# A change to a kernel

A Trainium2 kernel in Tile. Each change is traced through the code before it is run; then its result is given, and at the end why.

## The reference

~~~python
import numpy as np
import jax
import jax.numpy as jnp
def _softmax(x, axis=-1):
    return jax.nn.softmax(x, axis=axis)
def _gelu(x):
    return jax.nn.gelu(x, approximate=True)
def _silu(x):
    return jax.nn.silu(x)
def _sigmoid(x):
    return jax.nn.sigmoid(x)
def _layernorm(x, axis=-1, eps=1e-05):
    m = jnp.mean(x, axis=axis, keepdims=True)
    v = jnp.var(x, axis=axis, keepdims=True)
    return (x - m) / jnp.sqrt(v + eps)
def _scatter_add(tgt, idx, src, axis=0):
    return tgt.at[idx].add(src)
def _segment_sum(src, seg, n):
    return jax.ops.segment_sum(src, seg, n)
kernel_name = 'mk_sandwich_d1_jaxref_r8_67650f'
def setup_inputs(seed: int=0):
    np.random.seed(seed)
    _w = jnp.asarray
    def _L0_attn_setup():
        import jax, jax.numpy as jnp
        import numpy as np
        B, T, C = (4, 512, 256)
        key = jax.random.key(seed)
        k0, k1, k2, k3 = jax.random.split(key, 4)
        s = 0.02
        x = jax.random.normal(k0, (B, T, C), jnp.float32)
        W_act = jax.random.normal(k1, (C, 2 * C), jnp.float32) * s
        W_val = jax.random.normal(k2, (C, C), jnp.float32) * s
        W_rec = jax.random.normal(k3, (C, 2 * C), jnp.float32) * s
        return {'x': x, 'W_act': W_act, 'W_val': W_val, 'W_rec': W_rec}
    _L0_attn_in = _L0_attn_setup()
    def _L0_ffn_setup():
        import jax, jax.numpy as jnp
        import numpy as np
        B, S, H = (2, 64, 256)
        E, I, K = (64, 176, 6)
        NS = 2
        SH_I = I * NS
        key = jax.random.key(seed)
        ks = jax.random.split(key, 6)
        s = 0.02
        return {'hidden_states': jax.random.normal(ks[0], (B, S, H), jnp.float32), 'gate_w': jax.random.normal(ks[1], (E, H), jnp.float32) * s, 'experts_w1': jax.random.normal(ks[2], (E, I, H), jnp.float32) * s, 'experts_w2': jax.random.normal(ks[3], (E, H, I), jnp.float32) * s, 'shared_gate_up': jax.random.normal(ks[4], (2 * SH_I, H), jnp.float32) * s, 'shared_down': jax.random.normal(ks[5], (H, SH_I), jnp.float32) * s}
    _L0_ffn_in = _L0_ffn_setup()
    _d = {'L0_attn_x': _L0_attn_in['x'], 'L0_attn_W_act': _L0_attn_in['W_act'], 'L0_attn_W_val': _L0_attn_in['W_val'], 'L0_attn_W_rec': _L0_attn_in['W_rec'], 'L0_ffn_gate_w': _L0_ffn_in['gate_w'], 'L0_ffn_experts_w1': _L0_ffn_in['experts_w1'], 'L0_ffn_experts_w2': _L0_ffn_in['experts_w2'], 'L0_ffn_shared_gate_up': _L0_ffn_in['shared_gate_up'], 'L0_ffn_shared_down': _L0_ffn_in['shared_down']}
    _x0 = _d['L0_attn_x']
    _d['L0_attn_x'] = jax.random.normal(jax.random.fold_in(jax.random.key(seed), 1), (2, 512, 256), dtype=_x0.dtype)
    del _x0
    return _d
def reference(L0_attn_x, L0_attn_W_act, L0_attn_W_val, L0_attn_W_rec, L0_ffn_gate_w, L0_ffn_experts_w1, L0_ffn_experts_w2, L0_ffn_shared_gate_up, L0_ffn_shared_down):
    def _L0_attn_ref(x, W_act, W_val, W_rec):
        import jax, jax.numpy as jnp
        import numpy as np
        B, T, C = (4, 512, 256)
        Bx, Tx, Cx = x.shape
        shifted = jnp.concatenate([jnp.zeros_like(x[:, :1]), x[:, :-1]], axis=1)
        ct = jnp.concatenate([shifted, x], axis=-1)
        xv = jax.nn.sigmoid(jax.nn.relu(jnp.einsum('btk,ck->btc', ct, W_act)))
        z = xv.reshape(Bx, Tx, Cx // 2, 2)
        re, im = (z[..., 0], z[..., 1])
        mag = jnp.sqrt(re * re + im * im)
        m = jax.lax.cummax(mag, axis=1)
        re, im = (re / m, im / m)
        def cmul(a, b):
            ar, ai = a
            br, bi = b
            return (ar * br - ai * bi, ar * bi + ai * br)
        re_p, im_p = jax.lax.associative_scan(cmul, (re, im), axis=1)
        kv = jnp.stack([re_p, im_p], axis=-1).reshape(Bx, Tx, Cx)
        r = jax.nn.sigmoid(jax.nn.relu(jnp.einsum('btk,ck->btc', ct, W_rec)))
        return jnp.einsum('btk,ck->btc', kv, W_val) * r ** 4
    def _L0_ffn_ref(hidden_states, gate_w, experts_w1, experts_w2, shared_gate_up, shared_down):
        import jax, jax.numpy as jnp
        import numpy as np
        B, S, H = (2, 64, 256)
        E, I, K = (64, 176, 6)
        NS = 2
        SH_I = I * NS
        orig_shape = hidden_states.shape
        x = hidden_states.reshape(-1, orig_shape[-1])
        router_logits = x @ gate_w.T
        probs = jax.nn.softmax(router_logits, axis=-1)
        topk_w, topk_idx = jax.lax.top_k(probs, K)
        topk_w = topk_w / jnp.sum(topk_w, axis=-1, keepdims=True)
        combine = jnp.sum(jax.nn.one_hot(topk_idx, E, dtype=x.dtype) * topk_w[..., None], axis=1)
        h = jax.nn.silu(jnp.einsum('th,eih->tei', x, experts_w1))
        y = jnp.einsum('tei,ehi->teh', h, experts_w2)
        routed_out = jnp.einsum('teh,te->th', y, combine)
        gu = x @ shared_gate_up.T
        g, u = jnp.split(gu, 2, axis=-1)
        shared_out = jax.nn.silu(g) * u @ shared_down.T
        return (routed_out + shared_out).reshape(orig_shape)
    x = L0_attn_x
    x = x + _layernorm(_L0_attn_ref(_layernorm(x, axis=-1), L0_attn_W_act, L0_attn_W_val, L0_attn_W_rec), axis=-1)
    x = x + _layernorm(_L0_ffn_ref(_layernorm(x, axis=-1), L0_ffn_gate_w, L0_ffn_experts_w1, L0_ffn_experts_w2, L0_ffn_shared_gate_up, L0_ffn_shared_down), axis=-1)
    return x
_drawn_inputs = setup_inputs
def setup_inputs(seed=0):
    import zlib
    import numpy as np
    out = dict(_drawn_inputs(seed))
    spreads = {}
    factors = {}
    for name, (base, spread) in spreads.items():
        noise = np.random.default_rng([zlib.crc32(name.encode()), seed]).standard_normal(out[name].shape)
        drawn = base * np.exp(spread * noise) if base else spread * noise
        out[name] = jnp.asarray(drawn.astype(out[name].dtype))
    for name, factor in factors.items():
        out[name] = (out[name] * factor).astype(out[name].dtype)
    return out
~~~

## The kernel

This version passes the check below. Parts that the changes do not touch are left out, as marked.

~~~python
from contextlib import ExitStack
import concourse.bass as bass
import concourse.tile as tile
from concourse import mybir
from concourse.bass import ts
from concourse.masks import make_identity
from concourse._compat import with_exitstack
F32 = mybir.dt.float32
BF16 = mybir.dt.bfloat16
I32 = mybir.dt.int32
U32 = mybir.dt.uint32
AF = mybir.ActivationFunctionType
ALU = mybir.AluOpType
AX = mybir.AxisListType
P = 128
B, T, C = 2, 512, 256
NT = B * T
NTT = NT // P
TPB = T // P
KC = C // P
E, I, TOPK = 64, 176, 6
IB = I - P
SH = 352
EPS = 1e-5
SH_CHUNKS = [(0, 128), (128, 128), (256, 96)]
CAP = NT
NOV = NT * TOPK // P
FLOAT = 1
G = 2
NG = E // G
DEST = C + E
ROW = DEST + E
WROW = 2 * I + C
SEL = 131072.0
MAGIC = 12582912.0
NEG = -3.0e38
GONE = -3.3e38
FAR = 1048576.0
ORDERED = {mybir.EngineType.PE, mybir.EngineType.DVE, mybir.EngineType.Activation, mybir.EngineType.SP}
SYNC = mybir.DependencyInfo(mybir.DependencyClass.Sync, mybir.DependencyReason.DATA)
@with_exitstack
def block_kernel(ctx: ExitStack, tc, x, w_act, w_rec, w_val, gate, wa, wb, wb_one, sh_gu, sh_dn, out):
    nc = tc.nc
    const = ctx.enter_context(tc.tile_pool(name="const", bufs=1))
    data = ctx.enter_context(tc.tile_pool(name="data", bufs=1))
    stat = ctx.enter_context(tc.tile_pool(name="stat", bufs=4))
    FIRST, SECOND = 9, 3
    wpool = ctx.enter_context(tc.tile_pool(name="wpool", bufs=FIRST))
    dram = ctx.enter_context(tc.tile_pool(name="dram", bufs=1, space=bass.MemoryType.DRAM))
    ps = ctx.enter_context(tc.tile_pool(name="ps", bufs=7, space=bass.MemoryType.PSUM))
    mix_stack = ExitStack()
    work = mix_stack.enter_context(tc.tile_pool(name="work", bufs=2))
    mix = mix_stack.enter_context(tc.tile_pool(name="mix", bufs=1))
    x_sb = data.tile([P, NTT, C], F32, name="x_sb")
# ... lines 55 to 59 left out
    w_act_sb = mix.tile([P, 4, C], F32, name="w_act_sb")
    nc.sync.dma_start(w_act_sb, w_act.rearrange("(k p) c -> p k c", p=P))
    w_rec_sb = mix.tile([P, 4, C], F32, name="w_rec_sb")
    nc.sync.dma_start(w_rec_sb, w_rec.rearrange("(k p) c -> p k c", p=P))
    w_val_sb = mix.tile([P, 2, C], F32, name="w_val_sb")
    nc.sync.dma_start(w_val_sb, w_val.rearrange("r p c -> p r c"))
    gate_sb = const.tile([P, KC, E], F32, name="gate_sb")
    nc.sync.dma_start(gate_sb, gate.rearrange("(k p) e -> p k e", p=P))
    sh_gu_sb = const.tile([P, KC, 2 * SH], F32, name="sh_gu_sb")
    nc.sync.dma_start(sh_gu_sb, sh_gu.rearrange("(k p) j -> p k j", p=P))
    sh_dn_sb = const.tile([P, len(SH_CHUNKS), C], F32, name="sh_dn_sb")
# ... lines 71 to 73 left out
    def load_weights(g, pool):
        wa_sb = pool.tile([P, G, WROW], F32, tag="wa", name="wa_sb")
        nc.sync.dma_start(wa_sb, wa[g * G : (g + 1) * G].rearrange("g p r -> p g r"))
        wb_sb = pool.tile([G * IB, G, C], F32, tag="wb", name="wb_sb")
        nc.sync.dma_start(wb_sb, wb[g])
        weights[g] = (wa_sb, wb_sb)
    ident = const.tile([P, P], F32, name="ident")
    make_identity(nc, ident)
    eps_sb = const.tile([P, 1], F32, name="eps_sb")
    nc.gpsimd.memset(eps_sb, EPS)
    upper = const.tile([P, P], BF16, name="upper")
# ... lines 85 to 89 left out
    ones = const.tile([P, P], BF16, name="ones")
    nc.gpsimd.memset(ones, 1.0)
    big = const.tile([P, P], BF16, name="big")
# ... lines 93 to 97 left out
    iota_i = const.tile([P, P], I32, name="iota_i")
    nc.gpsimd.iota(iota_i, pattern=[[1, P]], base=0, channel_multiplier=0)
    iota_f = const.tile([P, P], F32, name="iota_f")
    nc.gpsimd.tensor_copy(iota_f, iota_i)
    part_i = const.tile([P, 1], I32, name="part_i")
    nc.gpsimd.iota(part_i, pattern=[[0, 1]], base=0, channel_multiplier=1)
    part_f = const.tile([P, 1], F32, name="part_f")
    nc.gpsimd.tensor_copy(part_f, part_i)
    where = const.tile([P, NTT, 2], BF16, name="where")
    nc.gpsimd.tensor_scalar(where[:, :, 0], iota_f[:, :NTT], 1.0, None, ALU.add)
    nc.gpsimd.tensor_copy(where[:, :, 1], part_f.to_broadcast([P, NTT]))
    ecap = const.tile([P, E], BF16, name="ecap")
    nc.gpsimd.memset(ecap, 0.0)
    nc.gpsimd.tensor_scalar(ecap[0:1, :], iota_f[0:1, :E], float(CAP), None, ALU.mult)
    blank = const.tile([P, ROW], F32, name="blank")
    nc.gpsimd.memset(blank[:, :DEST], 0.0)
    nc.gpsimd.iota(blank[:, DEST:].bitcast(I32), pattern=[[0, E]], base=int(FAR), channel_multiplier=0)
    xs_d = dram.tile([E * CAP, ROW], F32, name="xs_d")
    xs_v = xs_d.rearrange("(e r) c -> r e c", e=E)
    for e in range(0, E, 16):
        nc.sync.dma_start(xs_v[:P, e : e + 16, :], blank.unsqueeze(1).to_broadcast([P, 16, ROW]))
    tok_d = dram.tile([NT, ROW], F32, name="tok_d")
    tok_v = tok_d.rearrange("(i p) c -> p i c", p=P)
    for g in range(FIRST):
        load_weights(g, wpool)
    tok = data.tile([P, NTT, ROW], F32, name="tok")
    first_i = const.tile([P, NTT], I32, name="first_i")
# ... lines 125 to 131 left out
    first_f = const.tile([P, NTT], F32, name="first_f")
    nc.gpsimd.tensor_copy(first_f, first_i)
    y_d = dram.tile([NT * TOPK, C], F32, name="y_d")
    y_sh = data.tile([P, NTT, C], F32, name="y_sh")
    order = ExitStack()
    order.enter_context(tc.manual_schedule(engines=ORDERED))
    def inverse_root(var, n, tag):
        r = stat.tile([P, n], F32, tag=tag, name=tag)
        nc.scalar.activation(r, var, AF.Ln, bias=eps_sb)
        nc.scalar.activation(r, r, AF.Exp, scale=-0.5)
        return r
    def logs():
        nc.scalar.preload_act_table_set("natural_log_exp_and_others")
    def measured(src, mv):
        st = stat.tile([P, 6], F32, tag="st", name="st")
        nc.vector.bn_stats(st, src)
        nc.vector.bn_aggr(mv, st)
    xnT = mix.tile([P, KC, B, T + 1], F32, name="xnT")
    nc.gpsimd.memset(xnT[:, :, :, 0:1], 0.0)
    z = mix.tile([P, 2, B, T], F32, name="z")
    r4 = mix.tile([P, NTT, C], F32, name="r4")
    def first_norm(b):
        xn = work.tile([P, TPB, C], F32, tag="xn", name="xn", bufs=2)
        for i in range(0, TPB, 2):
            mv = stat.tile([P, 2, 2], F32, tag="mv", name="mv")
            for j in range(2):
                measured(x_sb[:, b * TPB + i + j, :], mv[:, j, :])
            rstd = inverse_root(mv[:, :, 1], 2, "rstd2")
            for j in range(2):
                nc.vector.tensor_scalar(
                    xn[:, i + j, :], x_sb[:, b * TPB + i + j, :], mv[:, j, 0:1], rstd[:, j : j + 1],
                    ALU.subtract, ALU.mult,
                )
        return xn
    H = T // 2
    def to_channels(b, u, xn):
        pt = ps.tile([P, KC, H], F32, tag="ps", name="pt")
        for k in range(KC):
            for i in range(H // P):
                nc.tensor.transpose(pt[:, k, ts(i, P)], xn[:, u * (H // P) + i, ts(k, P)], ident)
        nc.scalar.copy(xnT[:, :, b, 1 + u * H : 1 + (u + 1) * H], pt)
    sq = mix.tile([P, 2, NT], F32, name="sq")
    mm, t1 = sq[:, 0, :], sq[:, 1, :]
    cm = mix.tile([P, NT], F32, name="cm")
    rm = mix.tile([P, NT], F32, name="rm")
    def project_z(b, u):
        pz = ps.tile([P, 2, H], F32, tag="ps", name="pz")
        for ri in range(2):
            for kk in range(4):
                o = u * H + kk // KC
                nc.tensor.matmul(
                    pz[:, ri, :],
                    w_act_sb[:, kk, ts(ri, P)],
                    xnT[:, kk % KC, b, o : o + H],
                    start=(kk == 0),
                    stop=(kk == 3),
                )
        zu = z[:, :, b, ts(u, H)]
        nc.scalar.activation(zu, pz, AF.Sigmoid)
        nc.scalar.activation(sq[:, :, b * T + u * H : b * T + (u + 1) * H], zu, AF.Square)
    def project_r(b):
        for i in range(b * TPB, (b + 1) * TPB, 2):
            pr = ps.tile([P, 2, C], F32, tag="ps", name="pr")
            for j in range(2):
                t0 = ((i + j) % TPB) * P
                for kk in range(4):
                    o = t0 + kk // KC
                    nc.tensor.matmul(
                        pr[:, j, :],
                        xnT[:, kk % KC, b, o : o + P],
                        w_rec_sb[:, kk, :],
                        start=(kk == 0),
                        stop=(kk == 3),
                    )
            rr = r4[:, i : i + 2, :]
            nc.scalar.activation(rr, pr, AF.Sigmoid)
            nc.scalar.activation(rr, rr, AF.Square)
            nc.scalar.activation(rr, rr, AF.Square)
    def largest(b, u, n):
        lo = b * T + u * n
        s = slice(lo, lo + n)
        nc.vector.tensor_scalar(t1[:, s], t1[:, s], 0.25, None, ALU.max)
        nc.vector.scalar_tensor_tensor(mm[:, s], mm[:, s], 0.25, t1[:, s], ALU.max, ALU.add)
        yield
        nc.vector.tensor_tensor_scan(
            cm[:, s], mm[:, s], mm[:, s], cm[:, lo - 1 : lo] if u else 0.0, ALU.max, ALU.max
        )
        nc.scalar.activation(t1[:, s], cm[:, s], AF.Ln)
        nc.scalar.activation(rm[:, s], t1[:, s], AF.Exp, scale=-0.5)
        nc.scalar.activation(t1[:, s], rm[:, s], AF.Square)
        yield
    def divide(b, u, n):
        s = slice(b * T + u * n, b * T + (u + 1) * n)
        nc.vector.scalar_tensor_tensor(mm[:, s], t1[:, s], -0.5, cm[:, s], ALU.mult, ALU.mult)
        nc.vector.scalar_tensor_tensor(rm[:, s], mm[:, s], 1.5, rm[:, s], ALU.add, ALU.mult)
        yield
        zu = z[:, :, b, ts(u, n)]
        nc.vector.scalar_tensor_tensor(
            zu, zu, 0.5, rm[:, s].unsqueeze(1).to_broadcast([P, 2, n]), ALU.max, ALU.mult
        )
        yield
    def times(dst, low):
        shape = list(dst.shape)
        m = mix.tile([P, 2 * T], F32, tag="m", name="m", bufs=2)
        size = 1
        for d in shape[2:]:
            size *= d
        halves = []
        for u in range(2):
            h = m[:, u * T : u * T + 2 * size]
            if len(shape) == 3:
                h = h.rearrange("p (r n) -> p r n", r=2)
            else:
                h = h.rearrange("p (r n h) -> p r n h", r=2, n=shape[2])
            nc.vector.tensor_mul(h, dst, low[:, u : u + 1].to_broadcast(shape))
            halves.append(h)
        yield
        nc.vector.tensor_sub(dst[:, 0], halves[0][:, 0], halves[1][:, 1])
        nc.vector.tensor_add(dst[:, 1], halves[0][:, 1], halves[1][:, 0])
        yield
    LEVELS = 3
    def ups(b, u, n):
        for k in range(LEVELS):
            h = 1 << k
            v = z[:, :, b, ts(u, n)].rearrange("p r (n w) -> p r n w", w=2 * h)
            yield from times(v[:, :, :, 2 * h - 1], v[:, :, :, h - 1])
    def across(b):
        ends = z[:, :, b, :].rearrange("p r (n w) -> p r n w", w=1 << LEVELS)[:, :, :, (1 << LEVELS) - 1]
        for k in range(T.bit_length() - 1 - LEVELS):
            h = 1 << k
            v = ends.rearrange("p r (n w h) -> p r n w h", w=2, h=h)
            yield from times(v[:, :, :, 1, :], v[:, :, :, 0, h - 1 : h])
    def downs(b):
        for k in reversed(range(LEVELS)):
            h = 1 << k
            v = z[:, :, b, :].rearrange("p r (n w) -> p r n w", w=2 * h)
            yield from times(v[:, :, 1:, h - 1], v[:, :, :-1, 2 * h - 1])
    def chain(*parts):
        for part in parts:
            yield from part
    x2T = data.tile([P, KC, NT], F32, name="x2T")
    hsh = data.tile([P, len(SH_CHUNKS), NT], F32, name="hsh")
    sel = data.tile([P, NTT, E], BF16, name="sel")
    lg = data.tile([P, NTT, E + 10], F32, name="lg")
    nc.gpsimd.memset(lg[:, :, E : E + 2], NEG)
    none_sel = const.tile([P, E], BF16, name="none_sel")
    nc.gpsimd.memset(none_sel, 0.0)
    rank = data.tile([P, NTT, E], F32, name="rank")
    slot_i = data.tile([P, NTT, TOPK], I32, name="slot_i")
    shift = data.tile([P, NTT], F32, name="shift")
    cnt = ps.tile([P, E], F32, tag="cnt", name="cnt", bufs=1)
    scatters = []
    def values(b):
        pvs = []
        for i in range(0, TPB, 2):
            pv = ps.tile([P, 2, C], F32, tag="ps", name="pv")
            for j in range(2):
                for ri in range(2):
                    nc.tensor.matmul(
                        pv[:, j, :], z[:, ri, b, ts(i + j, P)], w_val_sb[:, ri, :],
                        start=(ri == 0), stop=(ri == 1),
                    )
                pvs.append(pv[:, j, :])
        return pvs
    def token_tile(t, pv):
        xt = x_sb[:, t, :]
        y = work.tile([P, C], F32, tag="y", name="y", bufs=4)
        nc.vector.scalar_tensor_tensor(y, r4[:, t, :], 0.0625, pv, ALU.max, ALU.mult)
        mv = stat.tile([P, 2], F32, tag="mv_y", name="mv_y")
        measured(y, mv)
        rstd = inverse_root(mv[:, 1:2], 1, "rstd_y")
        yield
        nc.vector.scalar_tensor_tensor(xt, y, rstd, xt, ALU.mult, ALU.add)
        mv2 = stat.tile([P, 2], F32, tag="mv_x", name="mv_x")
        measured(xt, mv2)
        rstd2 = inverse_root(mv2[:, 1:2], 1, "rstd_x")
        nc.vector.scalar_tensor_tensor(
            shift[:, t : t + 1], mv[:, 0:1], -1.0, rstd, ALU.mult, ALU.mult
        )
        yield
        off = stat.tile([P, 1], F32, tag="off_x", name="off_x")
        nc.vector.scalar_tensor_tensor(off, mv2[:, 0:1], -1.0, rstd2, ALU.mult, ALU.mult)
        nc.scalar.activation(tok[:, t, :C], xt, AF.Identity, bias=off, scale=rstd2)
        pt = ps.tile([P, KC, P], F32, tag="ps", name="pt")
        for k in range(KC):
            nc.tensor.transpose(pt[:, k, :], tok[:, t, ts(k, P)], ident)
        nc.scalar.copy(x2T[:, :, ts(t, P)], pt)
        pl = ps.tile([P, E], F32, tag="ps", name="pl")
        for k in range(KC):
            nc.tensor.matmul(
                pl, x2T[:, k, ts(t, P)], gate_sb[:, k, :], start=(k == 0), stop=(k == KC - 1)
            )
        lt = lg[:, t, :]
        nc.scalar.copy(lt[:, :E], pl)
        yield
        nc.vector.max(lt[:, E + 2 :], lt[:, :E])
        nc.vector.memset(lt[:, E + 8 :], NEG)
        rest = work.tile([P, E + 2], F32, tag="rest", name="rest", bufs=2)
        nc.vector.match_replace(rest, lt[:, E + 2 :], lt[:, : E + 2], GONE)
        nc.vector.tensor_scalar(sel[:, t, :], rest[:, :E], (NEG + GONE) / 2, None, ALU.is_lt)
        code = ps.tile([P, E], F32, tag="ps", name="code")
        nc.tensor.matmul(code, ones, ecap, start=True, stop=False)
        for j in range(t):
            nc.tensor.matmul(code, ones, sel[:, j, :], start=False, stop=False)
        nc.tensor.matmul(code, upper, sel[:, t, :], start=False, stop=False)
        nc.tensor.matmul(code, big, sel[:, t, :], start=False, stop=True)
        nc.tensor.matmul(cnt, ones, sel[:, t, :], start=(t == 0), stop=(t == NTT - 1))
        low = stat.tile([P, 1], F32, tag="low", name="low")
        nc.scalar.activation(low, lt[:, E + 2 : E + 3], AF.Copy, scale=-1.0)
        ex = work.tile([P, TOPK], F32, tag="ex", name="ex", bufs=2)
        tsum = stat.tile([P, 1], F32, tag="tsum", name="tsum")
        nc.scalar.activation(ex, lt[:, E + 2 : E + 8], AF.Exp, bias=low, accum_out=tsum)
        comb = tok[:, t, C:DEST]
        nc.scalar.activation(comb, lt[:, :E], AF.Exp, bias=low)
        nc.vector.tensor_tensor_scan(
            tok[:, t, DEST:].bitcast(I32), sel[:, t, :], none_sel, first_f[:, t : t + 1], ALU.add, ALU.add
        )
        yield
        nc.vector.reciprocal(tsum, tsum)
        nc.scalar.activation(comb, comb, AF.Copy, scale=tsum)
        slot = stat.tile([P, 8], F32, tag="slot", name="slot", bufs=2)
        nc.vector.max(slot, code)
        nc.vector.tensor_scalar(slot_i[:, t, :], slot[:, :TOPK], -(SEL + 1.0), None, ALU.add)
        nc.scalar.copy(rank[:, t, :], code)
        for k in range(TOPK):
            ins = nc.gpsimd.indirect_dma_start(
                out=xs_d[:, :],
                out_offset=bass.IndirectOffsetOnAxis(ap=slot_i[:, t, k : k + 1].bitcast(U32), axis=0),
                in_=tok[:, t, :],
                in_offset=None,
            ).ins
            tc.declare_no_dep(ins, group="scatters", reason="slots are distinct")
            tc.add_to_no_dep_group("scatters", ins)
            scatters.append(ins)
        yield
    COURSE = [int(c) for c in "01020130101212232333"]
    def token_tiles(b, fill, late, count):
        pvs = values(b)
        gens = [token_tile(b * TPB + i, pvs[i]) for i in range(TPB)]
        for n, i in enumerate(COURSE):
            next(gens[i])
            if n >= late:
                for _ in range(count):
                    next(fill, None)
    def shared_up(j, b):
        o, n = SH_CHUNKS[j]
        pg = ps.tile([P, T], F32, tag="ps", name="pg")
        pu = ps.tile([P, T], F32, tag="ps", name="pu")
        for pp, off in ((pg, o), (pu, SH + o)):
            for k in range(KC):
                nc.tensor.matmul(
                    pp[:n, :],
                    sh_gu_sb[:, k, off : off + n],
                    x2T[:, k, ts(b, T)],
                    start=(k == 0),
                    stop=(k == KC - 1),
                )
        nc.scalar.activation(hsh[:n, j, ts(b, T)], pg[:n, :], AF.Silu)
        return pu
    def shared_mul(j, b, pu):
        n = SH_CHUNKS[j][1]
        hT = hsh[:n, j, ts(b, T)]
        nc.vector.tensor_mul(hT, hT, pu[:n, :])
    def shared_down(b):
        for i in range(0, TPB, 2):
            psh = ps.tile([P, 2, C], F32, tag="ps", name="psh")
            for u in range(2):
                for j, (o, n) in enumerate(SH_CHUNKS):
                    nc.tensor.matmul(
                        psh[:, u, :],
                        hsh[:n, j, ts(b * TPB + i + u, P)],
                        sh_dn_sb[:n, j, :],
                        start=(j == 0),
                        stop=(j == len(SH_CHUNKS) - 1),
                    )
            nc.scalar.copy(y_sh[:, b * TPB + i : b * TPB + i + 2, :], psh)
    def in_one_go(steps):
        for _ in steps:
            pass
    logs()
    xn = first_norm(0)
    to_channels(0, 0, xn)
    xn1 = first_norm(1)
    project_z(0, 0)
    to_channels(0, 1, xn)
    logs()
    in_one_go(largest(0, 0, H))
    in_one_go(divide(0, 0, H))
    in_one_go(ups(0, 0, H))
    project_z(0, 1)
    logs()
    in_one_go(largest(0, 1, H))
    in_one_go(divide(0, 1, H))
    in_one_go(ups(0, 1, H))
    for u in range(2):
        to_channels(1, u, xn1)
        project_z(1, u)
    project_r(0)
    project_r(1)
    in_one_go(chain(across(0), downs(0)))
    logs()
    fill = chain(largest(1, 0, T), divide(1, 0, T), ups(1, 0, T), across(1), downs(1))
    token_tiles(0, fill, 11, 4)
    nc.sync.dma_start(tok_v[:, :TPB, :], tok[:, :TPB, :])
    homes = [cm[:, :T], rm[:, :T], mm[:, :T]]
    for j in range(len(SH_CHUNKS)):
        pu = shared_up(j, 0)
        n = SH_CHUNKS[j][1]
        nc.scalar.copy(homes[j][:n], pu[:n, :])
    in_one_go(fill)
    logs()
    token_tiles(1, iter(()), 0, 0)
    nc.sync.dma_start(tok_v[:, TPB:, :], tok[:, TPB:, :])
    for j in range(len(SH_CHUNKS)):
        shared_mul(j, 0, homes[j])
    for j in range(len(SH_CHUNKS)):
        shared_mul(j, 1, shared_up(j, 1))
    shared_down(0)
    shared_down(1)
    for t in range(NTT):
        nc.scalar.activation(x_sb[:, t, :], x_sb[:, t, :], AF.Identity, bias=shift[:, t : t + 1])
    mix_stack.close()
    moe = ctx.enter_context(tc.tile_pool(name="moe", bufs=1))
    hstack = ExitStack()
    wpool2 = hstack.enter_context(tc.tile_pool(name="wpool2", bufs=SECOND))
    hpool = hstack.enter_context(tc.tile_pool(name="hpool", bufs=2))
    for g in range(FIRST, FIRST + SECOND):
        load_weights(g, wpool2)
    cnt_sb = moe.tile([P, E], F32, name="cnt_sb")
    nc.vector.tensor_copy(cnt_sb, cnt)
    ext = moe.tile([P, E], F32, name="ext")
    nc.vector.tensor_scalar(ext, cnt_sb, 1.0, 1.0 / P, ALU.max, ALU.mult)
    nc.vector.tensor_scalar(ext, ext, -64.5 / P, MAGIC, ALU.add, ALU.add)
    nc.vector.tensor_scalar(ext, ext, -MAGIC, None, ALU.add)
    ovi = moe.tile([P, E], F32, name="ovi")
    nc.vector.tensor_tensor_scan(ovi, ext, ext, 0.0, ALU.add, ALU.max)
    base = moe.tile([P, E], F32, name="base")
    nc.vector.tensor_sub(base, ext, ovi)
    nc.vector.tensor_scalar(base, base, float(P), float(P), ALU.mult, ALU.add)
    total = moe.tile([P, 1], I32, name="total")
    nc.vector.tensor_scalar(total, ovi[:, E - 1 : E], -float(FLOAT), 0.0, ALU.add, ALU.max)
    ovr = moe.tile([P, E], F32, name="ovr")
    nc.vector.tensor_scalar(ovr, ovi, -float(FLOAT), None, ALU.add)
    off = moe.tile([P, E], F32, name="offr")
    nc.vector.tensor_scalar(off, base, float(FLOAT * P), None, ALU.add)
    def further(now, f):
        eid = stat.tile([P, 1], F32, tag="eid", name="eid")
        at = stat.tile([P, E], F32, tag="at", name="at")
        nc.vector.tensor_scalar(at, now, 0.0, None, ALU.is_le, ALU.add, accum_out=eid)
        nc.vector.tensor_scalar(eid, eid, float(E - 1), None, ALU.min)
        one = hpool.tile([P, E], F32, tag="one", name="one")
        nc.vector.tensor_scalar(one, iota_f[:, :E], eid, None, ALU.is_equal)
        ia = stat.tile([P, 1], I32, tag="ia", name="ia")
        nc.vector.scalar_tensor_tensor(ia, eid, float(P), part_f, ALU.mult, ALU.add)
        ib = stat.tile([P, 1], I32, tag="ib", name="ib")
        nc.vector.scalar_tensor_tensor(ib, eid, float(IB), part_f, ALU.mult, ALU.add)
        pick = hpool.tile([P, NTT, E], F32, tag="pick", name="pick", bufs=1)
        start = stat.tile([P, 1], F32, tag="start", name="start")
# ... lines 490 to 493 left out
        at_slot = stat.tile([P, NTT], F32, tag="at_slot", name="at_slot")
        nc.vector.tensor_reduce(at_slot, pick, AX.X, ALU.add)
        nc.vector.tensor_scalar(at_slot, at_slot, start, -(SEL + 1.0), ALU.subtract, ALU.add)
        tab = ps.tile([P, 2], F32, tag="ps", name="tab")
        for i in range(NTT):
            place = hpool.tile([P, P], BF16, tag="place", name="place", bufs=2)
            nc.vector.tensor_scalar(place, iota_f, at_slot[:, i : i + 1], None, ALU.is_equal)
            nc.tensor.matmul(tab, place, where[:, i, :], start=(i == 0), stop=(i == NTT - 1))
        tab_sb = stat.tile([P, 2], F32, tag="tab_sb", name="tab_sb")
        nc.vector.tensor_copy(tab_sb, tab)
        row = stat.tile([P, 1], F32, tag="row", name="row")
# ... lines 505 to 507 left out
        none = stat.tile([P, 1], F32, tag="none", name="none")
        nc.vector.tensor_scalar(none, row, 1.0, FAR, ALU.is_lt, ALU.mult)
        src = stat.tile([P, 1], I32, tag="src", name="src")
        nc.vector.scalar_tensor_tensor(src, row, -float(P), none, ALU.add, ALU.add)
        wa_f = hpool.tile([P, WROW], F32, tag="wa_f", name="wa_f", bufs=1)
# ... lines 513 to 518 left out
        wb_f = hpool.tile([IB, C], F32, tag="wb_f", name="wb_f", bufs=1)
# ... lines 520 to 525 left out
        xg = hpool.tile([P, ROW], F32, tag="xg_f", name="xg_f", bufs=1)
# ... lines 527 to 536 left out
        two = hpool.tile([P, E], F32, tag="two", name="two", bufs=1)
        nc.vector.tensor_mul(two, xg[:, C:DEST], one)
        wt = stat.tile([P, 1], F32, tag="wt", name="wt")
        nc.vector.tensor_reduce(wt, two, AX.X, ALU.add)
        nc.vector.tensor_mul(two, xg[:, DEST:].bitcast(I32), one)
        to = stat.tile([P, 1], F32, tag="to", name="to")
        nc.vector.tensor_reduce(to, two, AX.X, ALU.add)
        to_i = stat.tile([P, 1], I32, tag="to_i", name="to_i")
        nc.vector.tensor_copy(to_i, to)
        yield
        px = ps.tile([P, KC, P], F32, tag="ps", name="px")
        for k in range(KC):
            nc.tensor.transpose(px[:, k, :], xg[:, ts(k, P)], ident)
        xT = hpool.tile([P, KC, P], F32, tag="xT_f", name="xT_f", bufs=1)
        nc.vector.tensor_copy(xT, px)
        yield
        ph = ps.tile([P, I], F32, tag="ps", name="ph")
        for k in range(KC):
            nc.tensor.matmul(ph, xT[:, k, :], wa_f[:, ts(k, I)], start=(k == 0), stop=(k == KC - 1))
        h = hpool.tile([P, I], F32, tag="h_f", name="h_f", bufs=1)
        nc.scalar.activation(h, ph, AF.Silu)
        yield
        pt = ps.tile([P, 2, P], F32, tag="ps", name="pht")
        nc.tensor.transpose(pt[:, 0, :], h[:, :P], ident)
        nc.tensor.transpose(pt[:IB, 1, :], h[:, P:], ident)
        hT = hpool.tile([P, 2, P], F32, tag="hT_f", name="hT_f", bufs=1)
# ... lines 563 to 565 left out
        py = ps.tile([P, C], F32, tag="ps", name="py")
        nc.tensor.matmul(py, hT[:, 0, :], wa_f[:, 2 * I :], start=True, stop=False)
        nc.tensor.matmul(py, hT[:IB, 1, :], wb_f, start=False, stop=True)
        y = hpool.tile([P, C], F32, tag="y_f", name="y_f", bufs=1)
        nc.scalar.activation(y, py, AF.Copy, scale=wt)
        collect(y, to_i)
        yield
    def after_scatters(ins):
        for w in scatters:
            tc.add_manual_dep(ins, w.name, SYNC, reason="reads what every scatter wrote")
    puts = []
    def collect(y, rows):
        ins = nc.gpsimd.indirect_dma_start(
            out=y_d[:, :],
            out_offset=bass.IndirectOffsetOnAxis(ap=rows.bitcast(U32), axis=0),
            in_=y,
            in_offset=None,
            bounds_check=TOPK * NT - 1,
            oob_is_err=False,
        ).ins
        tc.declare_no_dep(ins, group="puts", reason="rows of y_d are disjoint")
        tc.add_to_no_dep_group("puts", ins)
        puts.append(ins)
    def load(g):
        xg = hpool.tile([P, G, ROW], F32, tag="xg", name="xg", bufs=5)
        after_scatters(nc.sync.dma_start(xg, xs_v[:P, g * G : (g + 1) * G, :]).ins)
        return xg
    def turn(xg, g):
        px = ps.tile([P, G, KC, P], F32, tag="ps", name="px")
        for q in range(G):
            for k in range(KC):
                nc.tensor.transpose(px[:, q, k, :], xg[:, q, ts(k, P)], ident)
        cols = hpool.tile([P, 2, G], F32, tag="cols", name="cols", bufs=12)
        flat = xg.rearrange("p q r -> p (q r)")
        for u, o in enumerate((C + g * G, DEST + g * G)):
            nc.vector.tensor_copy(cols[:, u, :].bitcast(I32), flat[:, o : o + ROW + 2 : ROW + 1].bitcast(I32))
        xT = hpool.tile([P, G, KC, P], F32, tag="xT", name="xT")
        nc.vector.tensor_copy(xT, px)
        return xT, cols
    def up(xT, w1s):
        ph = ps.tile([P, G, I], F32, tag="ps", name="ph")
        for q, w1 in enumerate(w1s):
            for k in range(KC):
                nc.tensor.matmul(
                    ph[:, q, :], xT[:, q, k, :], w1[:, ts(k, I)], start=(k == 0), stop=(k == KC - 1)
                )
        h = hpool.tile([P, G * I], F32, tag="h", name="h")
        nc.scalar.activation(h[:, : G * P].rearrange("p (q c) -> p q c", q=G), ph[:, :, :P], AF.Silu)
        nc.scalar.activation(h[:, G * P :].rearrange("p (q c) -> p q c", q=G), ph[:, :, P:], AF.Silu)
        return h
    def turn_h(h):
        pt = ps.tile([P, G + 1, P], F32, tag="ps", name="pht")
        for q in range(G):
            nc.tensor.transpose(pt[:, q, :], h[:, ts(q, P)], ident)
        nc.tensor.transpose(pt[: G * IB, G, :], h[:, G * P :], ident)
        hT = hpool.tile([P, G + 1, P], F32, tag="hT", name="hT")
        nc.vector.tensor_copy(hT[:, :G, :], pt[:, :G, :])
        nc.vector.tensor_copy(hT[: G * IB, G, :], pt[: G * IB, G, :])
        return hT
    def down(hT, w2s, wts, rows):
        py = ps.tile([P, G, C], F32, tag="ps", name="py")
        for q, (w2a, w2b) in enumerate(w2s):
            nc.tensor.matmul(py[:, q, :], hT[:, q, :], w2a, start=True, stop=False)
            nc.tensor.matmul(py[:, q, :], hT[: G * IB, G, :], w2b, start=False, stop=True)
        y = hpool.tile([P, G, C], F32, tag="y", name="y", bufs=6)
        for q in range(G):
            nc.scalar.activation(y[:, q, :], py[:, q, :], AF.Copy, scale=wts[q])
            collect(y[:, q, :], rows[q])
    floats = []
    for f in range(FLOAT):
        now, at = ovi, base
        if f:
            now = moe.tile([P, E], F32, tag="now", name="now")
            nc.vector.tensor_scalar(now, ovi, -float(f), None, ALU.add)
            at = moe.tile([P, E], F32, tag="off", name="off")
# ... lines 641 to 643 left out
    def float_step(n):
        f, step = divmod(n - 2, 5)
        if 0 <= f < FLOAT:
            next(floats[f])
    AHEAD = 4
# ... lines 649 to 676 left out
    count = stat.tile([P, 1], I32, tag="count", name="count")
# ... lines 678 to 684 left out
    tpool = ctx.enter_context(tc.tile_pool(name="tpool", bufs=3))
# ... lines 686 to 688 left out
    for i in range(NTT):
        yks[i] = tpool.tile([P, TOPK, C], F32, tag="yk", name="yk", bufs=NTT)
        for eng, o in ((nc.sync, 0), (nc.scalar, half)):
            ins = eng.dma_start(yks[i][:, o : o + half, :], y_v[:, i, o : o + half]).ins
            for w in puts:
                tc.add_manual_dep(ins, w.name, SYNC, reason="reads what every block wrote")
    def total_up(i):
        yk = yks.pop(i)
        po = pos[i] = ps.tile([P, C], F32, tag="ps", name="po")
        nc.tensor.matmul(po, ident, y_sh[:, i, :], start=True, stop=False)
        pieces = [(0, half)] if i < NTT - 2 else [(k, k + 1) for k in range(half)]
        for o, u in pieces:
            nc.vector.tensor_add(yk[:, o:u, :], yk[:, o:u, :], yk[:, half + o : half + u, :])
        for k in range(half):
            nc.tensor.matmul(po, ident, yk[:, k, :], start=False, stop=(k == half - 1))
    def measure(i):
        mv = mvs[i] = stat.tile([P, 2], F32, tag="mv_o", name="mv_o")
        st = stat.tile([P, 6], F32, tag="st", name="st")
        nc.vector.bn_stats(st, pos[i])
        nc.vector.bn_aggr(mv, st)
        rstd = rstds[i] = stat.tile([P, 1], F32, tag="rstd_o", name="rstd_o")
        nc.scalar.activation(rstd, mv[:, 1:2], AF.Sqrt, bias=eps_sb)
    def put_out(i):
        po, mv, rstd = pos.pop(i), mvs.pop(i), rstds.pop(i)
        nc.vector.reciprocal(rstd, rstd)
        o_sb = tpool.tile([P, C], F32, tag="o_sb", name="o_sb", bufs=4)
        if i < NTT - 2:
            shift = stat.tile([P, 1], F32, tag="shift", name="shift")
# ... lines 717 to 722 left out
        b, t0 = i // TPB, (i % TPB) * P
# ... lines 724 to 733 left out
def kernel(**inputs):
# ... lines 735 to 757 left out
    args = [
        nc.dram_tensor(k, v.shape, mybir.dt.from_np(v.dtype), kind="ExternalInput").ap()
        for k, v in arrays.items()
    ]
    args.append(nc.dram_tensor("out", (B, T, C), F32, kind="ExternalOutput").ap())
# ... lines 763 to 767 left out
~~~

## The check

Each version is built for the chip and then run in the instruction-level simulator with its race detector on. The run must end, and the outputs must be finite and agree with the reference within bounds. A version can fail by a data race, a semaphore race, a deadlock, NaN or inf, wrong values, a read of memory that it has not written, or a refusal by the build. The simulator fills memory that was never written with NaN and refuses most reads of bytes that still belong to an earlier tile. Tile gives a tile its slot at its first write; tiles of one tag take their slots in the order in which the code first writes them, while other ready work may be reordered; a deadlock over slots is found when the kernel is built.

## Change 1, to the kernel above

~~~diff
--- before.py
+++ after.py
@@ -146,35 +146,38 @@
         st = stat.tile([P, 6], F32, tag="st", name="st")
         nc.vector.bn_stats(st, src)
         nc.vector.bn_aggr(mv, st)
+    H = T // 2
+    NPC = NT // H
+    TPC = H // P
     xnT = mix.tile([P, KC, B, T + 1], F32, name="xnT")
     nc.gpsimd.memset(xnT[:, :, :, 0:1], 0.0)
-    z = mix.tile([P, 2, B, T], F32, name="z")
     r4 = mix.tile([P, NTT, C], F32, name="r4")
-    def first_norm(b):
-        xn = work.tile([P, TPB, C], F32, tag="xn", name="xn", bufs=2)
-        for i in range(0, TPB, 2):
-            mv = stat.tile([P, 2, 2], F32, tag="mv", name="mv")
-            for j in range(2):
-                measured(x_sb[:, b * TPB + i + j, :], mv[:, j, :])
-            rstd = inverse_root(mv[:, :, 1], 2, "rstd2")
-            for j in range(2):
-                nc.vector.tensor_scalar(
-                    xn[:, i + j, :], x_sb[:, b * TPB + i + j, :], mv[:, j, 0:1], rstd[:, j : j + 1],
-                    ALU.subtract, ALU.mult,
-                )
-        return xn
-    H = T // 2
-    def to_channels(b, u, xn):
+    zs = [mix.tile([P, 2, H + 8], F32, tag=f"z{c}", name="z") for c in range(NPC)]
+    mv1s, xns = {}, {}
+    def norm_measure(c):
+        mv = mv1s[c] = stat.tile([P, TPC, 2], F32, tag="mv", name="mv")
+        for j in range(TPC):
+            measured(x_sb[:, c * TPC + j, :], mv[:, j, :])
+    def norm_apply(c):
+        mv = mv1s.pop(c)
+        rstd = inverse_root(mv[:, :, 1], TPC, "rstd2")
+        xn = xns[c] = work.tile([P, TPC, C], F32, tag="xn", name="xn", bufs=NPC)
+        for j in range(TPC):
+            nc.vector.tensor_scalar(
+                xn[:, j, :], x_sb[:, c * TPC + j, :], mv[:, j, 0:1], rstd[:, j : j + 1],
+                ALU.subtract, ALU.mult,
+            )
+    def to_channels(c):
+        b, u = divmod(c, 2)
+        xn = xns.pop(c)
         pt = ps.tile([P, KC, H], F32, tag="ps", name="pt")
         for k in range(KC):
-            for i in range(H // P):
-                nc.tensor.transpose(pt[:, k, ts(i, P)], xn[:, u * (H // P) + i, ts(k, P)], ident)
+            for i in range(TPC):
+                nc.tensor.transpose(pt[:, k, ts(i, P)], xn[:, i, ts(k, P)], ident)
         nc.scalar.copy(xnT[:, :, b, 1 + u * H : 1 + (u + 1) * H], pt)
-    sq = mix.tile([P, 2, NT], F32, name="sq")
-    mm, t1 = sq[:, 0, :], sq[:, 1, :]
-    cm = mix.tile([P, NT], F32, name="cm")
-    rm = mix.tile([P, NT], F32, name="rm")
-    def project_z(b, u):
+    sqs, cms, rms = {}, {}, {}
+    def project_z(c):
+        b, u = divmod(c, 2)
         pz = ps.tile([P, 2, H], F32, tag="ps", name="pz")
         for ri in range(2):
             for kk in range(4):
@@ -186,59 +189,71 @@
                     start=(kk == 0),
                     stop=(kk == 3),
                 )
-        zu = z[:, :, b, ts(u, H)]
-        nc.scalar.activation(zu, pz, AF.Sigmoid)
-        nc.scalar.activation(sq[:, :, b * T + u * H : b * T + (u + 1) * H], zu, AF.Square)
-    def project_r(b):
-        for i in range(b * TPB, (b + 1) * TPB, 2):
-            pr = ps.tile([P, 2, C], F32, tag="ps", name="pr")
-            for j in range(2):
-                t0 = ((i + j) % TPB) * P
-                for kk in range(4):
-                    o = t0 + kk // KC
-                    nc.tensor.matmul(
-                        pr[:, j, :],
-                        xnT[:, kk % KC, b, o : o + P],
-                        w_rec_sb[:, kk, :],
-                        start=(kk == 0),
-                        stop=(kk == 3),
-                    )
-            rr = r4[:, i : i + 2, :]
-            nc.scalar.activation(rr, pr, AF.Sigmoid)
-            nc.scalar.activation(rr, rr, AF.Square)
-            nc.scalar.activation(rr, rr, AF.Square)
-    def largest(b, u, n):
-        lo = b * T + u * n
-        s = slice(lo, lo + n)
-        nc.vector.tensor_scalar(t1[:, s], t1[:, s], 0.25, None, ALU.max)
-        nc.vector.scalar_tensor_tensor(mm[:, s], mm[:, s], 0.25, t1[:, s], ALU.max, ALU.add)
-        yield
+            nc.scalar.activation(zs[c][:, ri, 1 : 1 + H], pz[:, ri, :], AF.Sigmoid)
+        sq = sqs[c] = mix.tile([P, 2, H], F32, tag="sq", name="sq", bufs=3)
+        nc.scalar.activation(sq, zs[c][:, :, 1 : 1 + H], AF.Square)
+    prs = {}
+    def project_r(c):
+        b, u = divmod(c, 2)
+        pr = prs[c] = ps.tile([P, TPC, C], F32, tag="ps", name="pr")
+        for j in range(TPC):
+            for kk in range(4):
+                o = u * H + j * P + kk // KC
+                nc.tensor.matmul(
+                    pr[:, j, :],
+                    xnT[:, kk % KC, b, o : o + P],
+                    w_rec_sb[:, kk, :],
+                    start=(kk == 0),
+                    stop=(kk == 3),
+                )
+    def gate_sigmoid(c):
+        pr = prs.pop(c)
+        rr = r4[:, c * TPC : (c + 1) * TPC, :]
+        nc.scalar.activation(rr, pr, AF.Sigmoid)
+        nc.scalar.activation(rr, rr, AF.Square)
+        nc.scalar.activation(rr, rr, AF.Square)
+    def gate_logs(c):
+        pr = prs.pop(c)
+        rr = r4[:, c * TPC : (c + 1) * TPC, :]
+        nc.scalar.activation(rr, pr, AF.Relu)
+        nc.scalar.activation(rr, rr, AF.Exp, scale=-1.0)
+        nc.scalar.activation(rr, rr, AF.Ln, bias=1.0)
+        nc.scalar.activation(rr, rr, AF.Exp, scale=-4.0)
+    def largest(c):
+        sq = sqs[c]
+        nc.vector.tensor_scalar(sq[:, 1, :], sq[:, 1, :], 0.25, None, ALU.max)
+        nc.vector.scalar_tensor_tensor(sq[:, 0, :], sq[:, 0, :], 0.25, sq[:, 1, :], ALU.max, ALU.add)
+        yield
+        cm = cms[c] = mix.tile([P, H], F32, tag="cm", name="cm", bufs=3)
         nc.vector.tensor_tensor_scan(
-            cm[:, s], mm[:, s], mm[:, s], cm[:, lo - 1 : lo] if u else 0.0, ALU.max, ALU.max
-        )
-        nc.scalar.activation(t1[:, s], cm[:, s], AF.Ln)
-        nc.scalar.activation(rm[:, s], t1[:, s], AF.Exp, scale=-0.5)
-        nc.scalar.activation(t1[:, s], rm[:, s], AF.Square)
-        yield
-    def divide(b, u, n):
-        s = slice(b * T + u * n, b * T + (u + 1) * n)
-        nc.vector.scalar_tensor_tensor(mm[:, s], t1[:, s], -0.5, cm[:, s], ALU.mult, ALU.mult)
-        nc.vector.scalar_tensor_tensor(rm[:, s], mm[:, s], 1.5, rm[:, s], ALU.add, ALU.mult)
-        yield
-        zu = z[:, :, b, ts(u, n)]
+            cm, sq[:, 0, :], sq[:, 0, :], cms[c - 1][:, H - 1 :] if c % 2 else 0.0, ALU.max, ALU.max
+        )
+        yield
+    def roots(c):
+        sq, cm = sqs[c], cms[c]
+        rm = rms[c] = mix.tile([P, H], F32, tag="rm", name="rm", bufs=2)
+        nc.scalar.activation(sq[:, 1, :], cm, AF.Ln)
+        nc.scalar.activation(rm, sq[:, 1, :], AF.Exp, scale=-0.5)
+        nc.scalar.activation(sq[:, 1, :], rm, AF.Square)
+    def divide(c):
+        sq, cm, rm = sqs.pop(c), cms[c], rms.pop(c)
+        nc.vector.scalar_tensor_tensor(sq[:, 0, :], sq[:, 1, :], -0.5, cm, ALU.mult, ALU.mult)
+        nc.vector.scalar_tensor_tensor(rm, sq[:, 0, :], 1.5, rm, ALU.add, ALU.mult)
+        yield
+        zc = zs[c][:, :, 1 : 1 + H]
         nc.vector.scalar_tensor_tensor(
-            zu, zu, 0.5, rm[:, s].unsqueeze(1).to_broadcast([P, 2, n]), ALU.max, ALU.mult
+            zc, zc, 0.5, rm.unsqueeze(1).to_broadcast([P, 2, H]), ALU.max, ALU.mult
         )
         yield
     def times(dst, low):
         shape = list(dst.shape)
-        m = mix.tile([P, 2 * T], F32, tag="m", name="m", bufs=2)
+        m = mix.tile([P, 2 * H], F32, tag="m", name="m", bufs=2)
         size = 1
         for d in shape[2:]:
             size *= d
         halves = []
         for u in range(2):
-            h = m[:, u * T : u * T + 2 * size]
+            h = m[:, u * H : u * H + 2 * size]
             if len(shape) == 3:
                 h = h.rearrange("p (r n) -> p r n", r=2)
             else:
@@ -250,25 +265,32 @@
         nc.vector.tensor_add(dst[:, 1], halves[0][:, 1], halves[1][:, 0])
         yield
     LEVELS = 3
-    def ups(b, u, n):
+    W = 1 << LEVELS
+    def product(c):
+        zc = zs[c]
         for k in range(LEVELS):
             h = 1 << k
-            v = z[:, :, b, ts(u, n)].rearrange("p r (n w) -> p r n w", w=2 * h)
+            v = zc[:, :, 1 : 1 + H].rearrange("p r (n w) -> p r n w", w=2 * h)
             yield from times(v[:, :, :, 2 * h - 1], v[:, :, :, h - 1])
-    def across(b):
-        ends = z[:, :, b, :].rearrange("p r (n w) -> p r n w", w=1 << LEVELS)[:, :, :, (1 << LEVELS) - 1]
-        for k in range(T.bit_length() - 1 - LEVELS):
+        if c % 2:
+            yield from times(zc[:, :, W : W + 1], zc[:, :, 0:1])
+        ends = zc[:, :, 1 : 1 + H].rearrange("p r (n w) -> p r n w", w=W)[:, :, :, W - 1]
+        for k in range(H.bit_length() - 1 - LEVELS):
             h = 1 << k
             v = ends.rearrange("p r (n w h) -> p r n w h", w=2, h=h)
             yield from times(v[:, :, :, 1, :], v[:, :, :, 0, h - 1 : h])
-    def downs(b):
+        if not c % 2:
+            nc.scalar.copy(zs[c + 1][:, :, 0:1], zc[:, :, H : H + 1])
         for k in reversed(range(LEVELS)):
             h = 1 << k
-            v = z[:, :, b, :].rearrange("p r (n w) -> p r n w", w=2 * h)
-            yield from times(v[:, :, 1:, h - 1], v[:, :, :-1, 2 * h - 1])
+            o = 0 if c % 2 else 2 * h
+            yield from times(zc[:, :, o + h : 1 + H : 2 * h], zc[:, :, o : 1 + H - h : 2 * h])
     def chain(*parts):
         for part in parts:
             yield from part
+    def in_one_go(steps):
+        for _ in steps:
+            pass
     x2T = data.tile([P, KC, NT], F32, name="x2T")
     hsh = data.tile([P, len(SH_CHUNKS), NT], F32, name="hsh")
     sel = data.tile([P, NTT, E], BF16, name="sel")
@@ -281,18 +303,15 @@
     shift = data.tile([P, NTT], F32, name="shift")
     cnt = ps.tile([P, E], F32, tag="cnt", name="cnt", bufs=1)
     scatters = []
-    def values(b):
-        pvs = []
-        for i in range(0, TPB, 2):
-            pv = ps.tile([P, 2, C], F32, tag="ps", name="pv")
-            for j in range(2):
-                for ri in range(2):
-                    nc.tensor.matmul(
-                        pv[:, j, :], z[:, ri, b, ts(i + j, P)], w_val_sb[:, ri, :],
-                        start=(ri == 0), stop=(ri == 1),
-                    )
-                pvs.append(pv[:, j, :])
-        return pvs
+    def values(c):
+        pv = ps.tile([P, TPC, C], F32, tag="ps", name="pv")
+        for j in range(TPC):
+            for ri in range(2):
+                nc.tensor.matmul(
+                    pv[:, j, :], zs[c][:, ri, 1 + j * P : 1 + (j + 1) * P], w_val_sb[:, ri, :],
+                    start=(ri == 0), stop=(ri == 1),
+                )
+        return pv
     def token_tile(t, pv):
         xt = x_sb[:, t, :]
         y = work.tile([P, C], F32, tag="y", name="y", bufs=4)
@@ -364,16 +383,17 @@
             tc.add_to_no_dep_group("scatters", ins)
             scatters.append(ins)
         yield
-    COURSE = [int(c) for c in "01020130101212232333"]
-    def token_tiles(b, fill, late, count):
-        pvs = values(b)
-        gens = [token_tile(b * TPB + i, pvs[i]) for i in range(TPB)]
-        for n, i in enumerate(COURSE):
-            next(gens[i])
-            if n >= late:
-                for _ in range(count):
-                    next(fill, None)
-    def shared_up(j, b):
+    COURSE = [(0, 0), (1, 1), (0, 0), (1, 0), (0, 0), (1, 5), (0, 0), (1, 1), (0, 0), (1, 0)]
+    def token_tiles(c, fill):
+        pv = values(c)
+        if c + 1 < NPC:
+            project_r(c + 1)
+        gens = [token_tile(c * TPC + j, pv[:, j, :]) for j in range(TPC)]
+        for j, n in COURSE:
+            next(gens[j])
+            for _ in range(n):
+                next(fill, None)
+    def shared_mm(j, b):
         o, n = SH_CHUNKS[j]
         pg = ps.tile([P, T], F32, tag="ps", name="pg")
         pu = ps.tile([P, T], F32, tag="ps", name="pu")
@@ -386,12 +406,7 @@
                     start=(k == 0),
                     stop=(k == KC - 1),
                 )
-        nc.scalar.activation(hsh[:n, j, ts(b, T)], pg[:n, :], AF.Silu)
-        return pu
-    def shared_mul(j, b, pu):
-        n = SH_CHUNKS[j][1]
-        hT = hsh[:n, j, ts(b, T)]
-        nc.vector.tensor_mul(hT, hT, pu[:n, :])
+        return pg, pu
     def shared_down(b):
         for i in range(0, TPB, 2):
             psh = ps.tile([P, 2, C], F32, tag="ps", name="psh")
@@ -405,47 +420,67 @@
                         stop=(j == len(SH_CHUNKS) - 1),
                     )
             nc.scalar.copy(y_sh[:, b * TPB + i : b * TPB + i + 2, :], psh)
-    def in_one_go(steps):
+    raw = mix.tile([P, 2, len(SH_CHUNKS), T], F32, name="raw")
+    def shared_raw(j):
+        n = SH_CHUNKS[j][1]
+        for u, p in enumerate(shared_mm(j, 0)):
+            nc.scalar.copy(raw[:n, u, j, :], p[:n, :])
+    logs()
+    norm_measure(0)
+    norm_apply(0)
+    to_channels(0)
+    for c in (1, 2):
+        norm_measure(c)
+        norm_apply(c)
+    project_z(0)
+    norm_measure(3)
+    to_channels(1)
+    to_channels(2)
+    logs()
+    in_one_go(largest(0))
+    roots(0)
+    norm_apply(3)
+    in_one_go(divide(0))
+    project_z(1)
+    project_z(2)
+    to_channels(3)
+    project_r(0)
+    gate_sigmoid(0)
+    project_z(3)
+    first = product(0)
+    for _ in range(8):
+        next(first)
+    for steps in (largest(1), largest(2)):
         for _ in steps:
-            pass
+            next(first)
+            next(first)
+    in_one_go(first)
     logs()
-    xn = first_norm(0)
-    to_channels(0, 0, xn)
-    xn1 = first_norm(1)
-    project_z(0, 0)
-    to_channels(0, 1, xn)
-    logs()
-    in_one_go(largest(0, 0, H))
-    in_one_go(divide(0, 0, H))
-    in_one_go(ups(0, 0, H))
-    project_z(0, 1)
-    logs()
-    in_one_go(largest(0, 1, H))
-    in_one_go(divide(0, 1, H))
-    in_one_go(ups(0, 1, H))
-    for u in range(2):
-        to_channels(1, u, xn1)
-        project_z(1, u)
-    project_r(0)
-    project_r(1)
-    in_one_go(chain(across(0), downs(0)))
-    logs()
-    fill = chain(largest(1, 0, T), divide(1, 0, T), ups(1, 0, T), across(1), downs(1))
-    token_tiles(0, fill, 11, 4)
+    roots(1)
+    token_tiles(0, chain(divide(1), fill := product(1)))
+    gate_logs(1)
+    in_one_go(fill)
+    roots(2)
+    token_tiles(1, chain(divide(2), fill := product(2)))
     nc.sync.dma_start(tok_v[:, :TPB, :], tok[:, :TPB, :])
-    homes = [cm[:, :T], rm[:, :T], mm[:, :T]]
-    for j in range(len(SH_CHUNKS)):
-        pu = shared_up(j, 0)
-        n = SH_CHUNKS[j][1]
-        nc.scalar.copy(homes[j][:n], pu[:n, :])
+    gate_logs(2)
+    for j in range(2):
+        shared_raw(j)
+    in_one_go(chain(fill, largest(3)))
+    roots(3)
+    token_tiles(2, chain(divide(3), fill := product(3)))
+    gate_logs(3)
+    shared_raw(2)
     in_one_go(fill)
-    logs()
-    token_tiles(1, iter(()), 0, 0)
+    token_tiles(3, iter(()))
     nc.sync.dma_start(tok_v[:, TPB:, :], tok[:, TPB:, :])
-    for j in range(len(SH_CHUNKS)):
-        shared_mul(j, 0, homes[j])
-    for j in range(len(SH_CHUNKS)):
-        shared_mul(j, 1, shared_up(j, 1))
+    for j, (o, n) in enumerate(SH_CHUNKS):
+        nc.scalar.activation(hsh[:n, j, :T], raw[:n, 0, j, :], AF.Silu)
+        nc.vector.tensor_mul(hsh[:n, j, :T], hsh[:n, j, :T], raw[:n, 1, j, :])
+    for j, (o, n) in enumerate(SH_CHUNKS):
+        pg, pu = shared_mm(j, 1)
+        nc.scalar.activation(hsh[:n, j, T:], pg[:n, :], AF.Silu)
+        nc.vector.tensor_mul(hsh[:n, j, T:], hsh[:n, j, T:], pu[:n, :])
     shared_down(0)
     shared_down(1)
     for t in range(NTT):
~~~

### Trace

1. Hunks in order.
 - Norm hunk: `z` becomes four tiles `zs[c]` of [P, 2, 264], tags z0 to z3. The norm is split into `norm_measure` and `norm_apply`, with `xn` at bufs 4.
 - `sq` (bufs 3), `cm` (3) and `rm` (2) become rotating [P, ..., H] tiles.
 - `project_r` keeps its PSUM tile in `prs`. `gate_sigmoid` or `gate_logs` reads it later.
 - `largest`, `roots` and `divide` work per chunk. `times` uses `m` of 2*H.
 - `product(c)` replaces `ups`, `across` and `downs`, with a carry in column 0.
 - `values`, `token_tiles` and `COURSE` work per chunk of two token tiles.
 - `shared_mm` and `shared_raw` replace `shared_up`, using a new `raw` tile.
 - The driver is rewritten with `chain(divide(1), fill := product(1))` and its kin.

2. Indices of `project_z` and `project_r`. H=256, NPC=4, TPC=2. `to_channels(0)` writes xnT columns 1..256. `project_z(0)` reads from o=0 and o=1, so columns 0..256, with column 0 zeroed by the memset. Chunk 1 has o=256 and 257, so columns 256..512, written by `to_channels(0)` and `to_channels(1)`, both earlier. Chunk 2 reads b=1 after `to_channels(2)`. `project_r(3)` has o up to 256+128+1 and ends at 512. All are covered.

3. Does the new scan index correctly if it runs whole? Column p holds element p-1.
 - Even chunk, h=4, o=8: targets are 12, 20..252 (31) and sources 8..248 (31). h=1: targets 3..255 and sources 2..254, 127 each.
 - Odd chunk, o=0, h=4: targets 4..252 and sources 0..248, 32 each. h=2 gives 64 each and h=1 gives 128 each.
 - The carry multiplies column W=8, element 7, before the across levels. `H.bit_length() - 1 - LEVELS` = 5 levels serve 32 ends.
 - The largest `times` has size 128, so 2*size = 256 = H and the halves of `m` abut without overlap.

 The arithmetic is sound for a complete run.

4. Rotating slots. `sq` of chunk 3 takes chunk 0's slot. `project_z(3)` is written after `in_one_go(divide(0))`, the last reader. `cm` of chunk 3 takes chunk 0's slot after `largest(1)` and `divide(0)`. `rm` is used strictly in turn, and `m` is used by one product at a time. Each old tile's last reader is earlier in code order, so the ordered engines form no cycle.

5. PSUM. `ps` has 7 slots and `cnt` 1, so 8 banks. During `token_tiles(0)` the held tiles are `pv` (until both tiles' first steps) and `pr(1)` (until `gate_logs(1)`). Between them and `gate_logs(1)` come two each of pt, pl and code: `pr` plus six makes 7. The next `ps` tile is `pv` of chunk 1, after `gate_logs(1)`. No cycle there. [P,2,256] fp32 is 2048 bytes, one bank.

6. Gates and the shared path. `gate_logs` computes exp(-4 ln(1 + exp(-relu))), which is sigmoid^4 of the relu. The later max with 0.0625 changes nothing. `gate_sigmoid(0)` relies on that max, as before. `raw` j=0,1 are written after both batch-0 chunks filled x2T and j=2 later, all before the Silu reads. Only :n partitions are read.

7. Space, approximately, per partition.
 - Removed: z 8192, sq 8192, cm 4096, rm 4096, m 8192, xn 8192 = 40960.
 - Added: zs 8448, sq 6144, cm 3072, rm 2048, m 4096, xn 8192, raw 12288 = 44288, a growth of 3328.
 - Printed tiles: data 54816, wpool 9 x 6912 = 62208, const near 13504, fixed mix near 26656, work y, rest and ex near 4736, stat near 4400.
 - With 44288 the sum is near 210600, against about 208 KiB usable, by the Trainium skill's SBUF page.

 It fits by roughly 2 KiB on printed lines. Left-out stat tiles could shave this, and nothing printed exceeds it.

8. `first = product(0)`. It has 6+10+6 = 22 yields. Eight `next` calls come first, then `largest(1)` and `largest(2)` give 2 yields each with two `next(first)`: 8 more, 16 in all. No StopIteration. `in_one_go(first)` consumes the same named generator, so chunk 0 completes, with the carry copied into zs[1][:, :, 0:1].

9. `token_tiles(0, chain(divide(1), fill := product(1)))`. `COURSE` counts 1+5+1 = 7 calls of `next(fill, None)`. Calls 1 and 2 run the two parts of `divide(1)`. Calls 3 to 7 run five steps of `product(1)`: level 0 muls, level 0 sub/add, level 1 muls, level 1 sub/add, level 2 muls. The odd chunk's product has 6+2+10+6 = 24 steps, so 19 remain, to be emitted by `in_one_go(fill)`.

10. Is the outer `fill` still alive then? The argument is an unnamed chain generator, held only by the parameter of `token_tiles`. The caller's `fill` names the inner product. When `token_tiles` returns, the chain's last reference goes while it is suspended in `yield from part`. Python then closes it, and closing a generator suspended in `yield from` first closes the delegate. The delegate is the very `product(1)` object. A closed generator yields nothing, so `in_one_go(fill)` emits no instruction. The old driver named the chain itself, `fill = chain(...)`, and kept it alive between both uses, so it did not meet this.

11. Consequence for chunk 1. Level 2's `tensor_sub`/`tensor_add`, the carry multiply, the five across levels and the three down levels are never traced. zs[1] holds products over runs of at most 4 elements instead of prefix products over up to 512. `values(1)` multiplies these by `w_val_sb`. Every factor still has magnitude near 1, so the data are finite but their phases are wrong.

12. Chunks 2 and 3. `token_tiles(1, ...)` closes `product(2)` the same way after five steps. `in_one_go(chain(fill, largest(3)))` then runs only `largest(3)`. The `nc.scalar.copy(zs[c + 1][:, :, 0:1], ...)` for c=2 is never emitted, leaving zs[3] column 0 unwritten. Is it read? Only the carry step and the odd down levels read it, at step 7 or later, and `product(3)` is also cut after step 5. `values(3)` reads columns 1..256. So no unwritten byte is read, and no NaN comes from this.

13. Size of the error. Tokens 256..511 of batch 0 and nearly all of batch 1 get wrong y. Layer norm rescales y to unit variance and adds it to x, so the difference is of order one and also alters routing. Routing still picks six distinct experts and sends rows to distinct slots, so the run ends and stays finite.

14. Weighing. The closed generator is a matter of trace-time Python, certain on every schedule. The space margin is tight but positive on printed lines, and slots and PSUM showed no cycle. Parts of `further`, of `kernel` and of the tail are unseen and not touched. The forecast is a run that ends with finite outputs differing from the reference, because `product(1)`, `product(2)` and `product(3)` are truncated.

Verdict before the run: it gives wrong values (chance of passing: 5 in 100).

### Result

The version gave wrong values.

~~~text
output 0 (2, 512, 256): relative error 8.608e-01 (under 2e-2 is asked for); farthest at (1, 5, 211): -7.845632553100586 for 7.240617275238037
~~~

## Trying a fix

Step 10 found it, and steps 11 to 13 explain the 8.608e-01 against 2e-2 and the finite but wrong -7.845632553100586 for 7.240617275238037 at (1, 5, 211): a token of chunk 2. All three `fill := product(...)` calls need a chain that outlives `token_tiles`.

~~~diff
--- before.py
+++ after.py
@@ -458,9 +458,11 @@
     logs()
     roots(1)
-    token_tiles(0, chain(divide(1), fill := product(1)))
+    fill = chain(divide(1), product(1))
+    token_tiles(0, fill)
     gate_logs(1)
     in_one_go(fill)
     roots(2)
-    token_tiles(1, chain(divide(2), fill := product(2)))
+    fill = chain(divide(2), product(2))
+    token_tiles(1, fill)
     nc.sync.dma_start(tok_v[:, :TPB, :], tok[:, :TPB, :])
     gate_logs(2)
@@ -469,5 +471,6 @@
     in_one_go(chain(fill, largest(3)))
     roots(3)
-    token_tiles(2, chain(divide(3), fill := product(3)))
+    fill = chain(divide(3), product(3))
+    token_tiles(2, fill)
     gate_logs(3)
     shared_raw(2)
~~~

The name `fill` keeps each chain suspended, so the later `in_one_go` emits the remaining 19, 17 and 19 steps before `values` reads the chunk. No tile is added. The new risk is code never traced so far: the carry from `zs[2]`, the carry multiply and the odd down levels. Their indices and the 256-column halves of `m` check out, and `m` still serves one product at a time, so a pass is likely. Chance of passing: 92 in 100.

The patched version passed the check.

The pass confirms that the truncated products were the fault and that the newly traced carry and down levels agree with the reference; the patched version was not run on a chip. The patch cures the fault and gives up no part of the change. The three chains were mended together, so none is proven alone. "No tile is added" holds for tags and space only: the regained steps allocate further tiles of tag `m`. The other printed generators need no mending: they are named until their last use, as `first` is, or are dropped with no instruction left to emit.

## Why change 1 failed

The rule is Python's generator close, a language rule that the code brings into play: closing a generator suspended under `yield from` closes its delegate too. Before the change the name `fill` held the outer chain between its two uses. A chip would be harmed as well, since the lost instructions are absent from the program.

The trace in hindsight. The forecast of wrong values was right. Step 10 decided it; steps 9 and 12 hold.

Step 11 is false in "Every factor still has magnitude near 1 ... but their phases are wrong". Parts of z lie from 0.5 up to 1 and are divided by a running maximum, so a factor can fall towards 0.5. Long products can shrink, and magnitudes are wrong too.

Step 13 is false in "Layer norm rescales y to unit variance": `eps_sb` adds 1e-5 to the variance, so a vanishing y stays small.

Step 7 leaned on a space total with unseen tiles. The failing version already reached a comparison, and the patched version passed with every step traced, so the space and slot doubts of steps 4, 5 and 7 are settled for the check.

To carry over. When a change feeds a generator through a wrapper and resumes it later, check which object the later name holds and whether the wrapper stays referenced: dropping a chain suspended in `yield from` closes the inner generator, and its remaining instructions are never traced.
